# A change to a kernel

A Trainium2 kernel in raw Bass. Each change is traced through the code before it is run; then its result is given, and at the end why.

## The inputs

The reference program's inputs, by name, type and shape:

~~~text
x: float32 [16, 64, 512]
ctx_2048: float32 [16, 1601, 512]
L0_xattn_conv_w: float32 [64, 64]
L0_xattn_conv_b: float32 [64]
L0_xattn_bn_gamma: float32 [64]
L0_xattn_bn_beta: float32 [64]
L0_attn_Wq: float32 [512, 512]
L0_attn_Wk: float32 [512, 512]
L0_attn_Wv: float32 [512, 512]
L0_attn_Wo: float32 [512, 512]
L0_ffn_w1: float32 [2048, 512]
L0_ffn_g1: float32 [512]
L0_ffn_w2: float32 [512, 2048]
L0_ffn_g2: float32 [2048]
L1_xattn_decay: float32 []
L1_xattn_W_in: float32 [512, 512]
L1_xattn_b_in: float32 [512]
L1_xattn_W_out: float32 [512, 512]
L1_xattn_b_out: float32 [512]
L1_xattn_gamma: float32 [512]
L1_xattn_beta: float32 [512]
L1_attn_Wq: float32 [512, 512]
L1_attn_Wk: float32 [128, 512]
L1_attn_Wv: float32 [128, 512]
L1_attn_Wo: float32 [512, 512]
L1_ffn_gate_w: float32 [8, 512]
L1_ffn_gate_b: float32 [8]
L1_ffn_W1: float32 [8, 256, 512]
L1_ffn_W2: float32 [8, 512, 256]
L1_ffn_W3: float32 [8, 256, 512]
L1_ffn_Ws1: float32 [256, 512]
L1_ffn_Ws2: float32 [512, 256]
L1_ffn_Ws3: float32 [256, 512]
~~~

## The kernel

This version passes the check below. Parts that the changes do not touch are left out, as marked.

~~~python
import concourse.bass as bass
from concourse import mybir
from contextlib import ExitStack
F32 = mybir.dt.float32
F32R = mybir.dt.float32r
BF16 = mybir.dt.bfloat16
ALU = mybir.AluOpType
ACT = mybir.ActivationFunctionType
AX = mybir.AxisListType
P = 128
B, T, D = 16, 64, 512
NP = B // 2
KC = D // P
M = 1601
MF = M // P
ML = M - MF * P
# ... lines 17 to 25 left out
    def sb(self, name, shape, dt=F32):
        return self.ctx.enter_context(self.nc.sbuf_tensor(f"{self.name}_{name}", shape, dt))
    def ps(self, name, shape, dt=F32):
        return self.ctx.enter_context(self.nc.psum_tensor(f"{self.name}_{name}", shape, dt))
    def sem(self, name):
        self.sems.append(self.nc.alloc_semaphore(name=f"{self.name}_{name}"))
        return self.sems[-1]
# ... lines 33 to 38 left out
        self.eng, self.sem, self.n = eng, sem, 0
    def link(self, ins):
        self.n += 1
        ins.then_inc(self.sem, 1)
        self.eng.wait_ge(self.sem, self.n)
def bc(ap, *shape):
    return ap.to_broadcast(list(shape))
class Norm:
# ... lines 47 to 77 left out
    def vector_copy(self, nc, dve, p):
        cols = slice(p * P, (p + 1) * P)
        bank = self.ring[p % 2][:].rearrange("p (k n) -> p k n", k=KC)
# ... lines 81 to 111 left out
class Ternary:
    HC, PC = 4096, 1024
# ... lines 114 to 117 left out
        self.src = [w[n].rearrange("p a n -> p (a n)") for n in ("f1", "f2")]
        self.w1, self.w2 = ph.sb("w1", [P, KC, F], BF16), ph.sb("w2", [P, F // P, D], BF16)
        self.sums = ph.sb("sums", [P, 2, 4])
        self.part, self.total = ph.sb("part", [P, 2]), ph.sb("total", [P, 2])
        self.scale = ph.sb("scale", [P, 2, 2])
        self.sign = ph.sb("sign", [P, F // P])
    def scratch(self, ph):
        self.raw = ph.sb("tern_raw", [P, 2, self.HC])
# ... lines 126 to 151 left out
    def all_partitions(self, nc, pool, m):
        pool.wait_ge(self.s_part, m + 1)
        nc.gpsimd.partition_all_reduce(self.total[:, m:m + 1], self.part[:, m:m + 1], P,
                                       bass.bass_isa.ReduceOp.add).then_inc(self.s_tot, 1)
    def set_scale(self, nc, dve, m):
# ... lines 157 to 161 left out
        nc.vector.reciprocal(c[:, 1:2], c[:, 0:1]).then_inc(self.s_sc, 1)
        dve.wait_ge(self.s_sc, 2 * m + 2)
        if m == 1:
# ... lines 165 to 167 left out
            nc.vector.tensor_scalar(self.sign[:], self.sign[:], 1.0, c[:, 1:2], ALU.subtract, ALU.mult).then_inc(self.s_sgn, 1)
            dve.wait_ge(self.s_sgn, 2)
    def clip(self, nc, dve, n):
        i, j = n // 4, n % 4
        out, src = self.piece[:, n % 2, :], self.raw[:, i % 2, j * self.PC:(j + 1) * self.PC]
# ... lines 173 to 183 left out
        nc.vector.tensor_scalar(out, out, -1.0, ROUND, ALU.max, ALU.add).then_inc(self.s_clip, 1)
    def finish(self, nc, act, n):
# ... lines 186 to 189 left out
        nc.scalar.activation(dst[:, c:c + self.PC], self.piece[:, n % 2, :], ACT.Copy, bias=-ROUND).then_inc(self.s_w, 1)
def constants(nc, g):
    ph = Phase(nc, "const")
    made, used = ph.sem("made"), ph.sem("zeroed")
    with nc.Block() as block:
        @block.gpsimd
        def _(pool):
            pool.memset(g.ident[:], 0.0).then_inc(used, 1)
            pool.memset(g.identb[:], 0.0).then_inc(used, 1)
            pool.memset(g.flip[:], 0.0).then_inc(used, 1)
            pool.memset(g.causal[:], 0.0).then_inc(used, 1)
# ... lines 201 to 218 left out
def phase_a(nc, g, w):
    ph = Phase(nc, "a")
    sb, ps, sem = ph.sb, ph.ps, ph.sem
# ... lines 222 to 248 left out
    s_x, s_cw = sem("x"), sem("weights")
# ... lines 250 to 256 left out
    s_en, s_mx, s_exp, s_cws, s_a2p, s_a2 = (sem(n) for n in ("energy", "max", "exp", "cws", "a2_psum", "a2"))
    s_out, s_oc, s_bp, s_bn, s_y, s_xy = (sem(n) for n in ("out_psum", "out_read", "bn_psum", "bn_coef", "y", "x_added"))
# ... lines 259 to 304 left out
    with nc.Block() as block:
        @block.sync
        def _(sp):
# ... lines 308 to 312 left out
            for q in range(NP):
                sp.dma_start(g.X[:, q, :], xv[:, q, :]).then_inc(s_x, 16)
# ... lines 315 to 329 left out
        def _(pool):
            for n, src in enumerate((w["conv_b"], w["bn_gamma"], w["bn_beta"])):
                for h in range(2):
                    pool.dma_start(vec[h * T:(h + 1) * T, n:n + 1], src.rearrange("(c o) -> c o", o=1)).then_inc(s_cw, 16)
            pool.dma_start(vec[:, 3:4], w["decay"].to_broadcast([P, 1])).then_inc(s_d, 16)
# ... lines 335 to 341 left out
            for p in range(NP):
                pool.wait_ge(s_xn, p + 1)
                pool.tensor_tensor(g.X[:, p, :], g.X[:, p, :], xn[:, p % 2, :], ALU.add).then_inc(s_xt, 1)
                pool.tensor_scalar(xt[:, p, :], xn[:, p % 2, :], vec[:, 0:1], None, ALU.subtract).then_inc(s_xt, 1)
            for p in range(NP):
                pool.wait_ge(s_y, p + 1)
                pool.tensor_tensor(g.X[:, p, :], g.X[:, p, :], y[:, p % 2, :], ALU.add).then_inc(s_xy, 1)
            pool.wait_ge(s_xy, NP)
        @block.vector
        def _(dve):
            ch = Chain(dve, s_dch)
            dve.wait_ge(s_x, NP * 16)
            for p in range(NP):
                nc.vector.bn_stats(st[:, p, :], g.X[:, p, :]).then_inc(s_stat, 1)
# ... lines 356 to 359 left out
            nc.vector.tensor_scalar(sd[:], mv[:, :, 1], LN_EPS, None, ALU.add).then_inc(s_stat, 1)
            dve.wait_ge(s_sd, 1)
            ch.link(nc.vector.reciprocal(rstd[:], sd[:]))
            for p in range(NP):
# ... lines 364 to 366 left out
                nc.vector.tensor_scalar(xn[:, p % 2, :], g.X[:, p, :], mv[:, p, 0:1], rstd[:, p:p + 1],
                                        ALU.subtract, ALU.mult).then_inc(s_xn, 1)
# ... lines 369 to 374 left out
            nc.vector.tensor_reduce(g.wtot[:], wrow[:, T - 1:], AX.X, ALU.add).then_inc(s_wr, 1)
# ... lines 376 to 384 left out
            def take_out(p, h):
                dve.wait_ge(s_out, 2 * p + h + 1)
                rows = slice(h * T, (h + 1) * T)
                r = T * (1 - h)
                nc.vector.tensor_tensor(xt[rows, p, :], xt[rows, p, :], out[h][rows, :], ALU.subtract).then_inc(s_oc, 1)
# ... lines 390 to 392 left out
            def soft_max(p):
                dve.wait_ge(s_en, p + 1)
                if p >= 1:
                    dve.wait_ge(s_exp, p)
                nc.vector.tensor_reduce(nmax[:], en[:, 0:M], AX.X, ALU.max, negate=True).then_inc(s_mx, 1)
                dve.wait_ge(s_exp, p + 1)
# ... lines 399 to 402 left out
            def take_a2(p):
                for c in range(5):
                    n = 3 if c < 4 else 1
                    rows = P if c < 4 else ML
                    dve.wait_ge(s_a2p, 5 * p + c + 1)
                    bank = en[:, 512 * c:512 * c + 390] if c < 4 else ring[0][0:ML, 0:130]
# ... lines 409 to 422 left out
            for what in order_of("dve"):
                if what[0] == "T":
                    _, b, c, k = what
# ... lines 426 to 433 left out
            dve.wait_ge(s_oc, 2 * NP)
# ... lines 435 to 439 left out
            nc.vector.tensor_tensor(bn[:, 1:2], bn[:, 1:2], bn[:, 2:3], ALU.add).then_inc(s_bn, 1)
# ... lines 441 to 444 left out
            nc.vector.tensor_scalar(bn[:, 8:9], bn[:, 7:8], LN_EPS, None, ALU.add).then_inc(s_ev, 1)
# ... lines 446 to 449 left out
            nc.vector.tensor_tensor(bn[:, 13:14], vec[:, 2:3], bn[:, 12:13], ALU.subtract).then_inc(s_bn, 1)
# ... lines 451 to 454 left out
        def _(act):
            act.wait_ge(s_stat, 2 * NP + 1)
            nc.scalar.activation(sd[:], sd[:], ACT.Sqrt).then_inc(s_sd, 1)
            for p in range(NP):
                act.wait_ge(s_xnt, p + 1)
                nc.scalar.activation(xnT[:, :, p * P:(p + 1) * P], ring[p % 2][:].rearrange("p (k n) -> p k n", k=KC),
                                     ACT.Copy).then_inc(s_xnc, 1)
            act.wait_ge(s_d, 16)
            nc.scalar.activation(kk[:, 0:1], vec[:, 3:4], ACT.Exp, scale=-1.0).then_inc(s_k, 1)
            n = 0
            for what in order_of("act"):
                if what[0] == "T":
                    _, b, c, k = what
                    act.wait_ge(s_t[0], n + 1)
                    nc.scalar.activation(ctT[:, (4 * b + c) % 2, k, 0:chunk_cols(c)], ring[0][:, 0:chunk_cols(c)],
                                         ACT.Copy).then_inc(s_tc[0], 1)
                    n += 1
                else:
                    p = what[1]
                    act.wait_ge(s_mx, p + 1)
                    if p >= 1:
                        act.wait_ge(s_a2p, 5 * p)
                    nc.scalar.activation(E[:], en[:, 0:M], ACT.Exp, bias=nmax[:, 0:1], accum_out=rsum[:, 0:1])\
                        .then_inc(s_exp, 1)
# ... lines 479 to 487 left out
        def _(pe):
# ... lines 489 to 507 left out
            for s in pe_order():
                if s[0] == "T":
                    _, b, c, k = s
# ... lines 511 to 526 left out
                elif s[0] == "E":
                    _, b, c, k = s
# ... lines 529 to 538 left out
                elif s[0] == "O":
                    _, b, i = s
                    p, h = b // 2, b % 2
                    if i == 0:
                        pe.wait_ge(s_a2, 5 * (p + 1))
                        if p >= 1:
                            pe.wait_ge(s_oc, b - 1)
                            pe.wait_ge(s_ws, b - 1)
                    rows = P if i < MF else ML
# ... lines 548 to 552 left out
                elif s[0] == "A":
                    p = s[1]
                    pe.wait_ge(s_cws, p + 1)
                    for c in range(5):
                        if c == 4:
                            pe.wait_ge(s_tc[0], nt[0])
                        for j in range(3 if c < 4 else 1):
                            rows = P if c < 4 else ML
# ... lines 561 to 568 left out
def phase_b(nc, g, w, tern):
    ph = Phase(nc, "b")
    sb, ps, sem = ph.sb, ph.ps, ph.sem
# ... lines 572 to 587 left out
    s_qv, s_qvc, s_kp, s_kc, s_op = (sem(n) for n in ("qv_psum", "qv", "k_psum", "k", "out_psum"))
    s_sc, s_mx, s_nm, s_exp = sem("scores"), sem("max"), sem("nmax"), sem("exp")
    s_wt, s_wtc, s_av, s_ri, s_at, s_x = sem("wT_psum"), sem("wT"), sem("av_psum"), sem("rinv"), sem("aT"), sem("x")
    U = 2 * EC
    with nc.Block() as block:
        @block.sync
        def _(sp):
# ... lines 595 to 600 left out
        def _(pool):
# ... lines 602 to 604 left out
        def _(dve):
            def add_out(p):
                dve.wait_ge(s_op, p + 1)
                nc.vector.tensor_tensor(g.X[:, p, :], g.X[:, p, :], proj[1][:], ALU.add).then_inc(s_x, 1)
                dve.wait_ge(s_x, p + 1)
                nc.vector.bn_stats(g.st[:, p, :], g.X[:, p, :])
            norm.vector(nc, dve)
            for u in range(NP * U + 2):
# ... lines 613 to 618 left out
                if u < NP * U:
                    dve.wait_ge(s_sc, u + 1)
                    if u >= 4:
                        dve.wait_ge(s_exp, u - 3)
                    nc.vector.tensor_reduce(nmax[:, u % 4:u % 4 + 1], sc[u % 2][:], AX.X, ALU.max, negate=True)\
                        .then_inc(s_mx, 1)
                    dve.wait_ge(s_mx, u + 1)
# ... lines 626 to 628 left out
                if v >= 0:
                    p, h, e = v // U, v % U // EC, v % EC
                    dve.wait_ge(s_exp, v + 1)
                    nc.vector.reciprocal(rinv[:, v % 4:v % 4 + 1], rsum[:, v % 4:v % 4 + 1]).then_inc(s_ri, 1)
# ... lines 633 to 639 left out
            dve.wait_ge(s_x, NP)
        @block.scalar
        def _(act):
            def copy_proj(p):
                act.wait_ge(s_qv, 2 * p + 1)
                nc.scalar.activation(qk[:, p % 2, 0, :], proj[0][:], ACT.Copy).then_inc(s_qvc, 1)
                act.wait_ge(s_kp, p + 1)
                nc.scalar.activation(qk[:, p % 2, 1, :], proj[1][:], ACT.Copy).then_inc(s_kc, 1)
                act.wait_ge(s_qv, 2 * p + 2)
                nc.scalar.activation(vT[:, p % 2].rearrange("p k n -> p (k n)"), proj[0][:], ACT.Copy).then_inc(s_qvc, 1)
            norm.scalar(nc, act)
            copy_proj(0)
            for u in range(NP * U + 1):
                if u < NP * U:
# ... lines 654 to 658 left out
                    nc.scalar.activation(wts[:, u % 2, :], sc[u % 2][:], ACT.Exp, bias=nmax[:, u % 4:u % 4 + 1],
                                         scale=0.25, accum_out=rsum[:, u % 4:u % 4 + 1]).then_inc(s_exp, 1)
# ... lines 661 to 674 left out
        def _(pe):
            norm.tensor(nc, pe)
            xT = norm.xnT
            def project(p):
                tok = slice(p * P, (p + 1) * P)
                for j, n in enumerate("qkv"):
                    if p == 0:
                        pe.wait_ge(s_w[j], 16)
                    if n != "k" and 2 * p + j // 2 >= 1:
                        pe.wait_ge(s_qvc, 2 * p + j // 2)
                    if n == "k" and p >= 1:
                        pe.wait_ge(s_kc, p)
                        if p >= 2:
                            pe.wait_ge(s_x, p - 1)
                    if n != "v":
                        for k in range(KC):
                            last = nc.tensor.matmul(proj[j][:], xT[:, k, tok], wt[n][:, k, :],
                                                    start=(k == 0), stop=(k == KC - 1))
                        last.then_inc(s_qv if n == "q" else s_kp, 1)
                    else:
                        for f in range(KC):
                            for k in range(KC):
                                last = nc.tensor.matmul(proj[0][:, f * P:(f + 1) * P], wt["v"][:, k, f * P:(f + 1) * P],
                                                        xT[:, k, tok], start=(k == 0), stop=(k == KC - 1))
                        last.then_inc(s_qv, 1)
            def project_out(p):
# ... lines 701 to 703 left out
                if p + 1 < NP:
                    pe.wait_ge(s_kc, p + 2)
# ... lines 706 to 709 left out
            def scores(u):
                p, h, e = u // U, u % U // EC, u % EC
                if u % U == 0:
                    pe.wait_ge(s_qvc, 2 * (p + 1))
                    pe.wait_ge(s_kc, p + 1)
                if u >= 2:
                    pe.wait_ge(s_exp, u - 1)
                rows = slice(h * T, (h + 1) * T)
                nc.tensor.matmul(sc[u % 2][:], qk[rows, p % 2, 0, e * P:(e + 1) * P], qk[rows, p % 2, 1, :],
                                 start=True, stop=True).then_inc(s_sc, 1)
            def transposes(u):
                pe.wait_ge(s_exp, u + 1)
# ... lines 722 to 737 left out
            for u in range(NP * U + 1):
                if u + 1 < NP * U:
                    if (u + 1) % U == U // 2 and (u + 1) // U + 1 < NP:
                        project((u + 1) // U + 1)
# ... lines 742 to 750 left out
def phase_c(nc, g, w, tern):
    ph = Phase(nc, "c")
    w1, w2 = tern.w1, tern.w2
    sb, ps, sem = ph.sb, ph.ps, ph.sem
# ... lines 755 to 770 left out
    s_h, s_r, s_h2, s_ss2, s_rms2, s_hq, s_ht, s_hc, s_y, s_x = (
        sem(n) for n in ("h_psum", "relu", "square", "h_sq", "h_rms", "hq", "hqT_psum", "hqT", "y_psum", "x"))
    with nc.Block() as block:
        @block.sync
        def _(sp):
            sp.dma_start(g1[:], w["g1"].to_broadcast([P, D])).then_inc(s_g, 16)
            sp.dma_start(g2[:], w["g2"].to_broadcast([P, F])).then_inc(s_g, 16)
        @block.vector
        def _(dve):
            ch = Chain(dve, s_d)
            V = nc.vector
            def quant_x(p):
                c, r = c1[:, p % 2, :], xr[:, p % 2, :]
                dve.wait_ge(s_rms, p + 1)
                ch.link(V.reciprocal(c[:, 3:4], c[:, 2:3]))
                ch.link(V.scalar_tensor_tensor(r, norm.xn[:, p, :], c[:, 3:4], g1[:], ALU.mult, ALU.mult))
                ch.link(V.tensor_reduce(c[:, 4:5], r, AX.X, ALU.max, apply_absolute_value=True))
                ch.link(V.tensor_scalar(c[:, 4:5], c[:, 4:5], 1e-5, 1.0 / 127.0, ALU.max, ALU.mult))
                ch.link(V.reciprocal(c[:, 5:6], c[:, 4:5]))
                ch.link(V.tensor_scalar(r, r, c[:, 5:6], 127.0, ALU.mult, ALU.min))
                ch.link(V.tensor_scalar(r, r, -128.0, ROUND, ALU.max, ALU.add))
# ... lines 792 to 794 left out
                ch.link(V.tensor_tensor(c[:, 6:7], c[:, 4:5], tern.scale[:, 0, 0:1], ALU.mult))
                V.tensor_scalar(xq[:, p % 2, :], r, ROUND, None, ALU.subtract).then_inc(s_xq, 1)
            def quant_h(p):
# ... lines 798 to 800 left out
                ch.link(V.tensor_tensor_reduce(out=h, in0=h, in1=g2[:], scale=1.0, scalar=0.0, op0=ALU.mult, op1=ALU.max,
                                               accum_out=d[:, 4:5]))
                dve.wait_ge(s_rms2, p + 1)
                ch.link(V.reciprocal(d[:, 3:4], d[:, 2:3]))
                ch.link(V.tensor_scalar(d[:, 4:5], d[:, 4:5], d[:, 3:4], 1e-5, ALU.mult, ALU.max))
                ch.link(V.tensor_scalar(d[:, 4:5], d[:, 4:5], 1.0 / 127.0, None, ALU.mult))
                ch.link(V.reciprocal(d[:, 5:6], d[:, 4:5]))
                ch.link(V.tensor_tensor(d[:, 5:6], d[:, 5:6], d[:, 3:4], ALU.mult))
                ch.link(V.tensor_scalar(h, h, d[:, 5:6], 127.0, ALU.mult, ALU.min))
                ch.link(V.tensor_scalar(h, h, -128.0, ROUND, ALU.max, ALU.add))
                if p >= 2:
                    dve.wait_ge(s_ht, 2 * (p - 1))
                ch.link(V.tensor_tensor(d[:, 6:7], d[:, 4:5], tern.scale[:, 1, 0:1], ALU.mult))
                V.tensor_scalar(hq[:, p % 2, :], h, ROUND, None, ALU.subtract).then_inc(s_hq, 1)
            def add_y(p):
                dve.wait_ge(s_y, p + 1)
                V.scalar_tensor_tensor(g.X[:, p, :], yo[p % 2][:], c2[:, p % 2, 6:7], g.X[:, p, :], ALU.mult, ALU.add)\
                    .then_inc(s_x, 1)
                dve.wait_ge(s_x, p + 1)
                V.bn_stats(g.st[:, p, :], g.X[:, p, :])
# ... lines 821 to 833 left out
            dve.wait_ge(s_x, NP)
        @block.scalar
        def _(act):
            A = nc.scalar
            def square_x(p):
# ... lines 839 to 843 left out
                A.activation(junkx[:], norm.xn[:, p, :], ACT.Square, accum_out=c1[:, p % 2, 0:1]).then_inc(s_ss, 1)
                act.wait_ge(s_ss, p + 1)
                A.activation(c1[:, p % 2, 2:3], c1[:, p % 2, 0:1], ACT.Sqrt, scale=1.0 / D, bias=eps[:, 0:1]).then_inc(s_rms, 1)
            def copy_x(p):
# ... lines 848 to 850 left out
                A.activation(xqT[:, p % 2].rearrange("p k n -> p (k n)"), tr[0][:, 0:512], ACT.Copy).then_inc(s_xc, 1)
            def square_h(p):
                if p >= 2:
                    act.wait_ge(s_hq, p - 1)
                for q in range(4):
                    act.wait_ge(s_h, 4 * p + q + 1)
                    A.activation(hh[:, p % 2, q * 512:(q + 1) * 512], pre[q][:], ACT.Relu, scale=c1[:, p % 2, 6:7])\
                        .then_inc(s_r, 1)
                act.wait_ge(s_r, 4 * (p + 1))
                A.activation(hh[:, p % 2, :], hh[:, p % 2, :], ACT.Square).then_inc(s_h2, 1)
# ... lines 861 to 863 left out
                if p >= 2:
                    act.wait_ge(s_x, p - 1)
                A.activation(junkh[:], hh[:, p % 2, :], ACT.Square, accum_out=c2[:, p % 2, 0:1]).then_inc(s_ss2, 1)
                act.wait_ge(s_ss2, p + 1)
                A.activation(c2[:, p % 2, 2:3], c2[:, p % 2, 0:1], ACT.Sqrt, scale=1.0 / F, bias=eps[:, 0:1]).then_inc(s_rms2, 1)
            def copy_h(p):
                for q in range(2):
# ... lines 871 to 873 left out
                    A.activation(hqT[:, p % 2, 8 * q:8 * q + 8, :].rearrange("p k n -> p (k n)"), tr[1 - q][:],
                                 ACT.Copy).then_inc(s_hc, 1)
# ... lines 876 to 880 left out
            A.activation(g2[:], g2[:], ACT.Abs).then_inc(s_ga, 1)
# ... lines 882 to 893 left out
        def _(pe):
            def first(p):
# ... lines 896 to 900 left out
                for k in range(KC):
                    last = nc.tensor.transpose(tr[0][:, k * P:(k + 1) * P], xq[:, p % 2, k * P:(k + 1) * P], g.identb[:])
# ... lines 903 to 911 left out
            def second(p):
# ... lines 913 to 915 left out
                for q in range(2):
                    for k in range(8):
                        last = nc.tensor.transpose(tr[1 - q][:, k * P:(k + 1) * P],
                                                   hq[:, p % 2, (8 * q + k) * P:(8 * q + k + 1) * P], g.identb[:])
                    last.then_inc(s_ht, 1)
                if p >= 2:
                    pe.wait_ge(s_x, p - 1)
# ... lines 923 to 935 left out
def phase_d(nc, g, w):
    ph = Phase(nc, "d")
    sb, ps, sem = ph.sb, ph.ps, ph.sem
# ... lines 939 to 944 left out
    sm = sb("sm", [B, D])
# ... lines 946 to 957 left out
        sem(n) for n in ("dve_chain", "wsT_psum", "wsT", "sT_psum", "sT", "summary_psum", "summary", "broadcast", "y"))
    s_st, s_sd, s_z, s_xb, s_x = (sem(n) for n in ("stats2", "sd2", "z", "x_beta", "x"))
    with nc.Block() as block:
        @block.sync
        def _(sp):
# ... lines 963 to 965 left out
            sp.dma_start(b_out[:], w["b_out"].to_broadcast([B, D])).then_inc(s_c, 16)
            sp.dma_start(gam[:], w["ln_gamma"].to_broadcast([P, D])).then_inc(s_c, 16)
            sp.dma_start(bet[:], w["ln_beta"].to_broadcast([P, D])).then_inc(s_c, 16)
        @block.gpsimd
        def _(pool):
# ... lines 971 to 978 left out
            for p in range(NP):
                pool.wait_ge(norm.s_xn, p + 1)
                pool.tensor_tensor(g.X[:, p, :], g.X[:, p, :], bet[:], ALU.add).then_inc(s_xb, 1)
        @block.vector
        def _(dve):
            ch = Chain(dve, s_d)
            V = nc.vector
            def add_z(p):
                dve.wait_ge(s_z, p + 1)
                dve.wait_ge(s_xb, p + 1)
                V.scalar_tensor_tensor(g.X[:, p, :], yy[:, p, :], rstd[:, p:p + 1], g.X[:, p, :], ALU.mult, ALU.add)\
                    .then_inc(s_x, 1)
# ... lines 991 to 996 left out
            for k in range(KC):
                V.tensor_scalar(sT[:, k, :], srow[:, k * B:(k + 1) * B], 1.0 / M, bs[:, k:k + 1], ALU.mult, ALU.add)\
                    .then_inc(s_sc, 1)
            dve.wait_ge(s_m, 1)
            V.tensor_tensor(sm[:], small[0:B, :], b_out[:], ALU.add).then_inc(s_mc, 1)
            for p in range(NP):
                dve.wait_ge(s_sb, p + 1)
                dve.wait_ge(norm.s_xn, NP)
                V.tensor_tensor(yy[:, p, :], norm.xn[:, p, :], smb[p % 2][:], ALU.add).then_inc(s_y, 1)
# ... lines 1006 to 1011 left out
            V.tensor_scalar(sd[:], mv[:, :, 1], LN_EPS, None, ALU.add).then_inc(s_st, 1)
            dve.wait_ge(s_sd, 1)
            ch.link(V.reciprocal(rstd[:], sd[:]))
            for p in range(NP):
                V.scalar_tensor_tensor(yy[:, p, :], yy[:, p, :], mv[:, p, 0:1], gam[:], ALU.subtract, ALU.mult).then_inc(s_z, 1)
                if p >= 1:
                    add_z(p - 1)
                if p >= 2:
                    dve.wait_ge(s_x, p - 1)
                    V.bn_stats(g.st[:, p - 2, :], g.X[:, p - 2, :])
            add_z(NP - 1)
            for p in range(NP - 2, NP):
                dve.wait_ge(s_x, p + 1)
                V.bn_stats(g.st[:, p, :], g.X[:, p, :])
        @block.scalar
        def _(act):
# ... lines 1028 to 1031 left out
        def _(pe):
# ... lines 1033 to 1045 left out
                last = nc.tensor.matmul(small[0:B, :], sT[:, e, :], wout[:, e, :], start=(e == 0), stop=(e == KC - 1))
            last.then_inc(s_m, 1)
            pe.wait_ge(s_mc, 1)
            pe.wait_ge(s_sel, 1)
            for p in range(NP):
                if p >= 2:
                    pe.wait_ge(s_y, p - 1)
                nc.tensor.matmul(smb[p % 2][:], sel[:, p * P:(p + 1) * P], sm[:], start=True, stop=True).then_inc(s_sb, 1)
    ph.close()
def phase_e(nc, g, w):
    ph = Phase(nc, "e")
    sb, ps, sem = ph.sb, ph.ps, ph.sem
    wqkv = sb("wqkv", [P, KC, 768])
    wo = sb("wo", [P, KC, D])
    rope = sb("rope", [P, 3, 8])
# ... lines 1061 to 1069 stand in the diff
    mx, sm = sb("mx", [P, 2, 32]), sb("sm", [P, 2, 32])
    pq, pk = ps("q", [P, 512]), ps("kv", [P, 512])
    ring = [ps(f"ring{i}", [P, 512]) for i in range(2)]
    pS = ps("Sp", [P, 4, 512])
# ... lines 1074 to 1083 stand in the diff
        def _(sp):
            sp.dma_start(wqkv[:], w["wqkv"]).then_inc(s_w, 16)
            sp.dma_start(wo[:], w["wo1"]).then_inc(s_wo, 16)
            sp.dma_start(rope[:], w["rope"]).then_inc(s_rope, 16)
        @block.gpsimd
        def _(pool):
            pool.memset(vb[:], 0.0).then_inc(s_z, 1)
            pool.memset(mask2[:], 0.0).then_inc(s_m0, 1)
            pool.wait_ge(s_m0, 1)
            for n in range(8):
                col = mask2[:, n % 2:n % 2 + 1]
                pool.affine_select(out=col, in_=col, compare_op=ALU.is_ge, fill=1.0, base=16 * n - 1,
                                   pattern=[[0, 1]], channel_multiplier=-1).then_inc(s_m, 1)
                pool.wait_ge(s_m, 2 * n + 1)
                pool.affine_select(out=col, in_=col, compare_op=ALU.is_ge, fill=0.0, base=16 * n + 15,
                                   pattern=[[0, 1]], channel_multiplier=-1).then_inc(s_m, 1)
                pool.wait_ge(s_m, 2 * n + 2)
        @block.vector
        def _(dve):
            ch = Chain(dve, s_d)
# ... lines 1104 to 1115 stand in the diff
                        V.tensor_tensor(o[:, :, :, c], x[:, :, :, c],
# ... lines 1117 to 1177 stand in the diff
            A = nc.scalar
            def copy_q(p):
# ... lines 1180 to 1194 stand in the diff
                    act.wait_ge(s_t, 4 * p + r + 1)
                    A.activation(wT[:, i, r, :], ring[r % 2][:], ACT.Copy).then_inc(s_tc, 1)
# ... lines 1197 to 1210 stand in the diff
                        last = nc.tensor.matmul(dst, norm.xnT[:, k, tok], wqkv[:, k, c0:c0 + n],
                                                start=(k == 0), stop=(k == KC - 1))
# ... lines 1213 to 1218 stand in the diff
                    last = nc.tensor.transpose(ring[0][:, j * P:(j + 1) * P], qr[:, p % 2, j * P:(j + 1) * P], g.ident[:])
                last.then_inc(s_qt, 1)
                nc.tensor.transpose(ring[1][:, 0:P], qr[:, p % 2, 512:640], g.ident[:]).then_inc(s_kt, 1)
            def score(p):
                i = p % 2
                pe.wait_ge(s_qc, p + 1)
# ... lines 1225 to 1243 stand in the diff
                        pe.wait_ge((s_qc, s_kc)[r], (p + 2) * (r + 1))
                    for c in range(4):
                        a = S[:, i, r, 2 * c:2 * c + 2, :].rearrange("p a s -> p (a s)")
# ... lines 1247 to 1273 stand in the diff
    sb, ps, sem = ph.sb, ph.ps, ph.sem
    NE, NX, IC = 8, 9, 2
    EW = 2 * KC * 256 + IC * D
    raw = sb("raw", [P, 2, EW])
    wh, wl = sb("wh", [P, 2, EW], F32R), sb("wl", [P, 2, EW], F32R)
    graw = sb("graw", [P, KC, NE])
    gh, gl = sb("gh", [P, KC, NE], F32R), sb("gl", [P, KC, NE], F32R)
    gb = sb("gb", [P, NE])
    sc, bi, oh, tt = (sb(n, [P, NP, NE]) for n in ("sc", "bi", "oh", "tt"))
    dw = sb("dw", [P, NP, NX])
    i8 = sb("i8", [P, NE])
    m8 = sb("m8", [P, NP])
    sa = sb("sa", [P, 2, 512])
    hp = sb("hp", [P, 2, 512])
    hh, hl = sb("hh", [P, 2, IC, 512], F32R), sb("hl", [P, 2, IC, 512], F32R)
    pa = [ps(f"a{i}", [P, 512]) for i in range(2)]
    pb = [ps(f"b{i}", [P, 512]) for i in range(2)]
    py = [ps(f"y{i}", [P, 512]) for i in range(4)]
    norm = Norm(ph, g, pa, split=True)
    s_raw = [sem(f"raw{i}") for i in range(2)]
# ... lines 1294 to 1296 left out
    s_a, s_b, s_sa, s_hp, s_hh, s_hl, s_y, s_x = (
        sem(n) for n in ("a_psum", "b_psum", "silu", "product", "h_high", "h_low", "y_psum", "x"))
    NU = NX * 2 * IC
    with nc.Block() as block:
        @block.sync
        def _(sp):
            sp.dma_start(graw[:], w["gate"]).then_inc(s_gw, 16)
            sp.dma_start(gb[:], w["gate_b"].to_broadcast([P, NE])).then_inc(s_gw, 16)
            for e in range(NX):
# ... lines 1306 to 1308 left out
                for src, c in ((w["m1"], 0), (w["m3"], KC * 256), (w["m2"], 2 * KC * 256)):
                    v = src[e].rearrange("p a n -> p (a n)")
                    sp.dma_start(raw[:, e % 2, c:c + v.shape[1]], v).then_inc(s_raw[e % 2], 16)
        @block.vector
        def _(dve):
            ch = Chain(dve, s_d)
            V = nc.vector
            def low_weights(e):
# ... lines 1317 to 1319 left out
                V.tensor_tensor(wl[:, e % 2, :], raw[:, e % 2, :], wh[:, e % 2, :].bitcast(F32), ALU.subtract).then_inc(s_wl, 1)
            def gate():
                def per_tile(ap):
                    return ap.rearrange("p (a o) -> p a o", o=1).to_broadcast([P, NP, NE])
                def per_expert(ap):
                    return ap.rearrange("p (o e) -> p o e", o=1).to_broadcast([P, NP, NE])
# ... lines 1326 to 1330 left out
                ch.link(V.tensor_reduce(m8[:], lg, AX.X, ALU.max))
                V.tensor_tensor(sc[:], lg, per_tile(m8[:]), ALU.subtract).then_inc(s_ls, 1)
                dve.wait_ge(s_le, 1)
                ch.link(V.tensor_reduce(m8[:], sc[:], AX.X, ALU.add))
                ch.link(V.reciprocal(m8[:], m8[:]))
                ch.link(V.tensor_tensor(sc[:], sc[:], per_tile(m8[:]), ALU.mult))
                ch.link(V.tensor_tensor(bi[:], sc[:], per_expert(gb[:]), ALU.add))
                for r in range(2):
                    ch.link(V.tensor_reduce(m8[:], bi[:], AX.X, ALU.max))
                    ch.link(V.tensor_tensor(tt[:], bi[:], per_tile(m8[:]), ALU.is_equal))
                    ch.link(V.tensor_tensor(tt[:], tt[:], per_expert(i8[:]), ALU.mult))
                    ch.link(V.tensor_reduce(m8[:], tt[:], AX.X, ALU.min))
                    ch.link(V.tensor_tensor(oh[:], per_expert(i8[:]), per_tile(m8[:]), ALU.is_equal))
                    if r == 0:
                        ch.link(V.tensor_tensor(dw[:, :, 0:NE], oh[:], sc[:], ALU.mult))
                        ch.link(V.tensor_scalar(tt[:], oh[:], NEG, None, ALU.mult))
                        ch.link(V.tensor_tensor(bi[:], bi[:], tt[:], ALU.add))
                    else:
                        ch.link(V.tensor_tensor(tt[:], oh[:], sc[:], ALU.mult))
                        ch.link(V.tensor_tensor(dw[:, :, 0:NE], dw[:, :, 0:NE], tt[:], ALU.add))
            def add_y(j):
                e, h = j // 2, j % 2
                for t in range(4):
                    p = 4 * h + t
                    dve.wait_ge(s_y, 4 * j + t + 1)
                    V.scalar_tensor_tensor(g.X[:, p, :], py[t][:], dw[:, p, e:e + 1], g.X[:, p, :], ALU.mult, ALU.add)\
                        .then_inc(s_x, 1)
            dve.wait_ge(s_gw, 32)
            dve.wait_ge(s_gh, 1)
            V.tensor_tensor(gl[:], graw[:], gh[:].bitcast(F32), ALU.subtract).then_inc(s_gl, 1)
# ... lines 1361 to 1363 left out
            for u in range(NU):
# ... lines 1365 to 1373 left out
                V.tensor_tensor(hl[:, j % 2, c, :], hp[:, u % 2, :], hh[:, j % 2, c, :].bitcast(F32), ALU.subtract)\
# ... lines 1375 to 1378 left out
            dve.wait_ge(s_x, 8 * NX)
        @block.scalar
        def _(act):
            A = nc.scalar
            def high_weights(e):
# ... lines 1384 to 1386 left out
                A.activation(wh[:, e % 2, :], raw[:, e % 2, :], ACT.Copy).then_inc(s_wh, 1)
            act.wait_ge(s_gw, 32)
            A.activation(gh[:], graw[:], ACT.Copy).then_inc(s_gh, 1)
# ... lines 1390 to 1392 left out
            A.activation(sc[:], sc[:], ACT.Exp).then_inc(s_le, 1)
            for u in range(NU + 1):
                if u < NU:
# ... lines 1396 to 1398 left out
                    A.activation(sa[:, u % 2, :], pa[u % 2][:], ACT.Silu).then_inc(s_sa, 1)
                    if u % 4 == 1 and u // 4 + 1 < NX:
                        high_weights(u // 4 + 1)
                if u >= 1:
# ... lines 1403 to 1407 left out
                    A.activation(hh[:, j % 2, c, :], hp[:, v % 2, :], ACT.Copy).then_inc(s_hh, 1)
        @block.tensor
        def _(pe):
# ... lines 1411 to 1417 left out
            def up(u):
# ... lines 1419 to 1423 left out
                tok = slice(512 * h, 512 * h + 512)
# ... lines 1425 to 1433 left out
            def down(j):
                e, h = j // 2, j % 2
                pe.wait_ge(s_hl, IC * (j + 1))
                for t in range(4):
                    if j >= 1:
                        pe.wait_ge(s_x, 4 * (j - 1) + t + 1)
                    parts = []
                    for c in range(IC):
                        c0 = 2 * KC * 256 + c * D
                        cols = slice(t * P, (t + 1) * P)
# ... lines 1444 to 1448 left out
            for p in range(NP):
                tok = slice(p * P, (p + 1) * P)
# ... lines 1451 to 1489 left out
def store(nc, g, out, done):
    with nc.Block() as block:
        @block.sync
        def _(sp):
            sp.dma_start(out.rearrange("(a b) t n -> (b t) a n", b=2), g.X[:]).then_inc(done, 16)
            sp.wait_ge(done, 16)
def build(nc, w, out):
    with ExitStack() as mem:
        def sb(name, shape, dt=F32):
            return mem.enter_context(nc.sbuf_tensor(name, shape, dt))
        g = Shared()
        g.X = sb("X", [P, NP, D])
        g.ws = sb("ws", [B, D])
        g.ident, g.identb = sb("ident", [P, P]), sb("identb", [P, P], BF16)
        g.st = sb("st", [P, NP, 6])
        g.flip, g.halves = sb("flip", [P, P]), sb("halves", [P, P])
        g.causal, g.ones, g.wtot = sb("causal", [P, T]), sb("ones", [P, 1]), sb("wtot", [P, 1])
# ... lines 1507 to 1534 left out
~~~

## The check

Each version is built for the chip and then run in the instruction-level simulator with its race detector on. The run must end, and the outputs must be finite and agree with the reference within bounds. A version can fail by a data race, a semaphore race, a deadlock, NaN or inf, wrong values, a read of memory that it has not written, or a refusal by the build. The simulator fills memory that was never written with NaN and refuses most reads of bytes that still belong to an earlier tile.

## Change 1, to the kernel above

~~~diff
--- before.py
+++ after.py
@@ -1061,9 +1061,11 @@
     mask2 = sb("mask2", [P, 2])
     qr = sb("qr", [P, 2, 640])
     rt = sb("rt", [P, 640])
+    raw = sb("raw", [P, 2, 768])
+    causb = sb("causb", [P, 8, T], BF16)
     qT = sb("qT", [P, 2, 2, 4, T])
     kb = sb("kb", [P, 2, 2, 2, T])
-    vb = sb("vb", [P, 2, 2, 4, 32])
+    vb = sb("vb", [P, 3, 2, 4, 32])
     S = sb("S", [P, 2, 4, 8, T])
     wT = sb("wT", [P, 2, 4, 512])
     oT = sb("oT", [P, 2, 4, P])
@@ -1074,10 +1076,9 @@
     norm = Norm(ph, g, ring)
     s_w, s_wo, s_rope, s_m0, s_m = sem("wqkv"), sem("wo"), sem("rope"), sem("mask_zero"), sem("mask")
     s_d, s_z = sem("dve_chain"), sem("vb_zero")
-    s_pj, s_pr, s_v, s_qr, s_qt, s_qc = (sem(n) for n in ("proj_psum", "proj_read", "v", "rotated", "qkT_psum", "qkT"))
+    s_pj, s_pq, s_pkv, s_v, s_qr, s_qt, s_qc = (sem(n) for n in ("proj_psum", "q_read", "kv_read", "v", "rotated", "qkT_psum", "qkT"))
     s_kt, s_kc, s_rot = sem("kT_psum"), sem("kT"), sem("rotate_parts")
-    s_S, s_Sr, s_mx, s_sub, s_exp, s_sum, s_nrm = (
-        sem(n) for n in ("S_psum", "S_read", "max", "shifted", "exp", "sums", "weights"))
+    s_cb, s_S, s_sub, s_exp, s_nrm = (sem(n) for n in ("causal_bf16", "S_psum", "shifted", "exp", "weights"))
     s_t, s_tc, s_o, s_oc, s_y, s_x = (sem(n) for n in ("wT_psum", "wT", "out_psum", "out", "y_psum", "x"))
     with nc.Block() as block:
         @block.sync
@@ -1104,12 +1105,12 @@
             V = nc.vector
             def rotate(p):
                 i = p % 2
-                dve.wait_ge(s_pj, 2 * p + 2)
+                dve.wait_ge(s_pkv, p + 1)
                 if p >= 2:
                     dve.wait_ge(s_kt, p - 1)
-                for src, off, n in ((pq[:], 0, 512), (pk[:, 0:128], 512, 128)):
+                for off, n in ((0, 512), (512, 128)):
                     h = n // 16
-                    x = src.rearrange("p (h i c) -> p h i c", i=8, c=2)
+                    x = raw[:, i, off:off + n].rearrange("p (h i c) -> p h i c", i=8, c=2)
                     o = qr[:, i, off:off + n].rearrange("p (h i c) -> p h i c", i=8, c=2)
                     r = rt[:, off:off + n].rearrange("p (h i c) -> p h i c", i=8, c=2)
                     for c in range(2):
@@ -1117,61 +1118,69 @@
                                         rope[:, 0:1, :].to_broadcast([P, h, 8]), ALU.mult).then_inc(s_rot, 1)
                         V.tensor_tensor(r[:, :, :, c], x[:, :, :, 1 - c],
                                         rope[:, 2 - c:3 - c, :].to_broadcast([P, h, 8]), ALU.mult).then_inc(s_rot, 1)
+                v = raw[:, i, 640:768].rearrange("p (r g d) -> p r g d", g=2, d=16)
+                if p >= 3:
+                    dve.wait_ge(s_o, p - 2)
+                for b in range(2):
+                    for gg in range(2):
+                        V.tensor_copy(vb[gg * T:(gg + 1) * T, p % 3, b, :, gg * 16:gg * 16 + 16],
+                                      v[b * T:(b + 1) * T, :, gg, :]).then_inc(s_v, 1)
                 dve.wait_ge(s_rot, 8 * (p + 1))
                 V.tensor_tensor(qr[:, i, :], qr[:, i, :], rt[:], ALU.add).then_inc(s_qr, 1)
-                v = pk[:, 128:256].rearrange("p (r g d) -> p r g d", g=2, d=16)
-                if p >= 2:
-                    dve.wait_ge(s_o, p - 1)
-                for b in range(2):
-                    for gg in range(2):
-                        V.tensor_copy(vb[gg * T:(gg + 1) * T, i, b, :, gg * 16:gg * 16 + 16],
-                                      v[b * T:(b + 1) * T, :, gg, :]).then_inc(s_v, 1)
             def keys(p):
                 i = p % 2
                 dve.wait_ge(s_kt, p + 1)
                 for gg in range(2):
                     V.tensor_scalar(kb[:, i, :, gg, :], ring[1][:, 0:P].rearrange("p (b t) -> p b t", b=2),
                                     mask2[:, gg:gg + 1], None, ALU.mult).then_inc(s_kc, 1)
+            def half(p, h):
+                i, hr = p % 2, slice(2 * h, 2 * h + 2)
+                return (S[:, i, hr].rearrange("p r a s -> p (r a) s"), mx[:, i, 16 * h:16 * h + 16],
+                        sm[:, i, 16 * h:16 * h + 16], pS[:, hr, :].rearrange("p r (a s) -> p (r a) s", s=T))
             def weights(p):
-                i = p % 2
                 if p >= 2:
                     dve.wait_ge(s_t, 4 * (p - 1))
-                for r in range(4):
-                    dve.wait_ge(s_S, 4 * p + r + 1)
-                    V.tensor_tensor(S[:, i, r], pS[:, r, :].rearrange("p (a s) -> p a s", s=T),
-                                    g.causal[:].rearrange("p (o s) -> p o s", o=1).to_broadcast([P, 8, T]), ALU.add)\
-                        .then_inc(s_Sr, 1)
-                dve.wait_ge(s_Sr, 4 * (p + 1))
-                ch.link(V.tensor_reduce(mx[:, i, :], S[:, i].rearrange("p r a s -> p (r a) s"), AX.X, ALU.max))
-                V.tensor_tensor(S[:, i].rearrange("p r a s -> p (r a) s"), S[:, i].rearrange("p r a s -> p (r a) s"),
-                                mx[:, i, :].rearrange("p (a o) -> p a o", o=1).to_broadcast([P, 32, T]), ALU.subtract)\
-                    .then_inc(s_sub, 1)
+                for h in range(2):
+                    Sv, m, _, bank = half(p, h)
+                    dve.wait_ge(s_S, 4 * p + 2 * h + 2)
+                    ch.link(V.tensor_reduce(m, bank, AX.X, ALU.max))
+                    V.tensor_tensor(Sv, bank, m.rearrange("p (a o) -> p a o", o=1).to_broadcast([P, 16, T]), ALU.subtract)\
+                        .then_inc(s_sub, 1)
             def normalise(p):
-                i = p % 2
-                dve.wait_ge(s_exp, p + 1)
-                Sv = S[:, i].rearrange("p r a s -> p (r a) s")
-                ch.link(V.tensor_reduce(sm[:, i, :], Sv, AX.X, ALU.add))
-                ch.link(V.reciprocal(sm[:, i, :], sm[:, i, :]))
-                V.tensor_tensor(Sv, Sv, sm[:, i, :].rearrange("p (a o) -> p a o", o=1).to_broadcast([P, 32, T]), ALU.mult)\
-                    .then_inc(s_nrm, 1)
+                for h in range(2):
+                    Sv, _, z, _ = half(p, h)
+                    dve.wait_ge(s_exp, 2 * p + h + 1)
+                    ch.link(V.tensor_reduce(z, Sv, AX.X, ALU.add))
+                    ch.link(V.reciprocal(z, z))
+                    V.tensor_tensor(Sv, Sv, z.rearrange("p (a o) -> p a o", o=1).to_broadcast([P, 16, T]), ALU.mult)\
+                        .then_inc(s_nrm, 1)
             def add_y(p):
                 dve.wait_ge(s_y, p + 1)
                 V.tensor_tensor(g.X[:, p, :], g.X[:, p, :], pq[:], ALU.add).then_inc(s_x, 1)
                 dve.wait_ge(s_x, p + 1)
                 V.bn_stats(g.st[:, p, :], g.X[:, p, :])
             norm.vector(nc, dve)
+            V.tensor_copy(causb[:], g.causal[:].rearrange("p (o s) -> p o s", o=1).to_broadcast([P, 8, T]))\
+                .then_inc(s_cb, 1)
             dve.wait_ge(s_rope, 16)
             dve.wait_ge(s_z, 1)
             dve.wait_ge(s_m, 16)
             rotate(0)
             keys(0)
-            for p in range(NP):
-                weights(p)
+            rotate(1)
+            weights(0)
+            keys(1)
+            normalise(0)
+            for p in range(NP):
                 if p + 1 < NP:
-                    rotate(p + 1)
-                    keys(p + 1)
-                normalise(p)
+                    weights(p + 1)
+                if p + 2 < NP:
+                    rotate(p + 2)
+                if p + 1 < NP:
+                    normalise(p + 1)
                 add_y(p)
+                if p + 2 < NP:
+                    keys(p + 2)
             dve.wait_ge(s_x, NP)
         @block.scalar
         def _(act):
@@ -1180,15 +1189,30 @@
                 act.wait_ge(s_qt, p + 1)
                 A.activation(qT[:, p % 2].rearrange("p b j t -> p j b t"), ring[0][:].rearrange("p (j b t) -> p j b t", j=4, b=2),
                              ACT.Copy).then_inc(s_qc, 1)
+            def unload(p):
+                act.wait_ge(s_pj, 2 * p + 2)
+                if p >= 2:
+                    act.wait_ge(s_rot, 8 * (p - 1))
+                    act.wait_ge(s_v, 4 * (p - 1))
+                A.activation(raw[:, p % 2, 0:512], pq[:], ACT.Copy).then_inc(s_pq, 1)
+                A.activation(raw[:, p % 2, 512:768], pk[:, 0:256], ACT.Copy).then_inc(s_pkv, 1)
+            def exponentials(p):
+                for h in range(2):
+                    v = S[:, p % 2, 2 * h:2 * h + 2].rearrange("p r a s -> p (r a s)")
+                    act.wait_ge(s_sub, 2 * p + h + 1)
+                    A.activation(v, v, ACT.Exp, scale=0.25).then_inc(s_exp, 1)
             norm.scalar(nc, act)
+            unload(0)
+            unload(1)
             copy_q(0)
+            copy_q(1)
+            exponentials(0)
             for p in range(NP):
                 i = p % 2
-                act.wait_ge(s_sub, p + 1)
-                A.activation(S[:, i].rearrange("p r a s -> p (r a s)"), S[:, i].rearrange("p r a s -> p (r a s)"),
-                             ACT.Exp, scale=0.25).then_inc(s_exp, 1)
                 if p + 1 < NP:
-                    copy_q(p + 1)
+                    exponentials(p + 1)
+                if p + 2 < NP:
+                    unload(p + 2)
                 if p >= 2:
                     act.wait_ge(s_o, p - 1)
                 for r in range(4):
@@ -1197,14 +1221,19 @@
                 act.wait_ge(s_o, p + 1)
                 A.activation(oT[:, i].rearrange("p j (b t) -> p b j t", b=2), pk[:].rearrange("p (b j t) -> p b j t", b=2, j=4),
                              ACT.Copy).then_inc(s_oc, 1)
+                if p + 2 < NP:
+                    copy_q(p + 2)
         @block.tensor
         def _(pe):
             def project(p):
                 if p == 0:
                     pe.wait_ge(s_w, 16)
-                if p >= 2:
-                    pe.wait_ge(s_x, p - 1)
-                    pe.wait_ge(s_oc, p - 1)
+                if p >= 1:
+                    pe.wait_ge(s_pq, p)
+                    pe.wait_ge(s_pkv, p)
+                if p >= 3:
+                    pe.wait_ge(s_x, p - 2)
+                    pe.wait_ge(s_oc, p - 2)
                 tok = slice(p * P, (p + 1) * P)
                 for dst, c0, n in ((pq[:], 0, 512), (pk[:, 0:256], 512, 256)):
                     for k in range(KC):
@@ -1213,6 +1242,9 @@
                     last.then_inc(s_pj, 1)
             def transpose_qk(p):
                 pe.wait_ge(s_qr, p + 1)
+                if p == 1:
+                    pe.wait_ge(s_qc, 1)
+                    pe.wait_ge(s_kc, 2)
                 if p >= 2:
                     pe.wait_ge(s_tc, 4 * (p - 1))
                 for j in range(4):
@@ -1225,19 +1257,22 @@
                 pe.wait_ge(s_kc, 2 * (p + 1))
                 for r in range(4):
                     if p >= 1:
-                        pe.wait_ge(s_Sr, 4 * (p - 1) + r + 1)
+                        pe.wait_ge(s_sub, 2 * (p - 1) + r // 2 + 1)
+                    nc.tensor.matmul(pS[:, r, :], g.identb[:], causb[:].rearrange("p a s -> p (a s)"), start=True, stop=False)
                     rows = slice(32 * r, 32 * r + 32)
                     for b in range(2):
                         for jj in range(2):
                             c = (2 * b + jj) * P
                             last = nc.tensor.matmul(pS[:, r, c:c + P],
                                                     qT[rows, i, b, 2 * jj:2 * jj + 2, :].rearrange("p j t -> p (j t)"),
-                                                    kb[rows, i, b].rearrange("p g t -> p (g t)"), start=True, stop=True)
+                                                    kb[rows, i, b].rearrange("p g t -> p (g t)"), start=False,
+                                                    stop=(b == 1 and jj == 1))
                     last.then_inc(s_S, 1)
             def attend(p):
                 i = p % 2
-                pe.wait_ge(s_nrm, p + 1)
                 for r in range(4):
+                    if r % 2 == 0:
+                        pe.wait_ge(s_nrm, 2 * p + r // 2 + 1)
                     if 4 * p + r >= 2:
                         pe.wait_ge(s_tc, max(4 * p + r - 1, 1))
                     if r < 2 and p + 1 < NP:
@@ -1247,27 +1282,37 @@
                         last = nc.tensor.transpose(ring[r % 2][:, c * P:(c + 1) * P], a, g.ident[:])
                     last.then_inc(s_t, 1)
                 pe.wait_ge(s_tc, 4 * (p + 1))
-                pe.wait_ge(s_v, 4 * min(p + 2, NP))
+                pe.wait_ge(s_v, 4 * (p + 1))
+                pe.wait_ge(s_pkv, min(p + 3, NP))
+                pe.wait_ge(s_pq, min(p + 3, NP))
                 for r in range(4):
                     for b in range(2):
-                        last = nc.tensor.matmul(pk[32 * r:32 * r + 32, 256 * b:256 * b + 256], vb[:, i, b, r, :],
+                        last = nc.tensor.matmul(pk[32 * r:32 * r + 32, 256 * b:256 * b + 256], vb[:, p % 3, b, r, :],
                                                 wT[:, i, r, 256 * b:256 * b + 256], start=True, stop=True)
                 last.then_inc(s_o, 1)
                 pe.wait_ge(s_oc, p + 1)
                 if p == 0:
                     pe.wait_ge(s_wo, 16)
+                else:
+                    pe.wait_ge(s_x, p)
                 for j in range(4):
                     last = nc.tensor.matmul(pq[:], oT[:, i, j, :], wo[:, j, :], start=(j == 0), stop=(j == 3))
                 last.then_inc(s_y, 1)
             norm.tensor(nc, pe)
             project(0)
+            project(1)
             transpose_qk(0)
-            for p in range(NP):
-                score(p)
+            pe.wait_ge(s_cb, 1)
+            score(0)
+            transpose_qk(1)
+            for p in range(NP):
                 if p + 1 < NP:
-                    project(p + 1)
-                    transpose_qk(p + 1)
+                    score(p + 1)
+                if p + 2 < NP:
+                    project(p + 2)
                 attend(p)
+                if p + 2 < NP:
+                    transpose_qk(p + 2)
     ph.close()
 def phase_f(nc, g, w):
     ph = Phase(nc, "f")
~~~

### Trace

1. The hunks in order.
 - Allocations: new `raw` [P,2,768] fp32 and `causb` [P,8,T] BF16. `vb` grows from two slots to three.
 - Semaphores: `s_pr`, `s_Sr`, `s_mx` and `s_sum` go; `s_pq`, `s_pkv` and `s_cb` come.
 - `rotate`: reads `raw` instead of `pq`/`pk`, and the `vb` copies move ahead of the `s_rot` wait with slot `p % 3`.
 - `half`, `weights`, `normalise`: work on two halves, reading `pS` directly, without the mask add.
 - DVE order: `causb` copy, then a pipeline two tiles deep.
 - ACT: `unload` and `exponentials` are added, and `copy_q` moves to the end of the trip.
 - PE: new waits in `project` and `transpose_qk`; `score` starts each bank with an identity matmul; `attend` waits per half; the order is two deep.

2. Names and space. The first tuple has seven targets and seven names, the second five and five. No visible line of the phase uses a removed name. Growth is 6144 + 1024 + 1024 = 8192 bytes per partition. The visible phase E buffers come to about 82 KB, but the total including `Norm` cannot be formed. PSUM stays at `pq`, `pk`, two rings and four banks of `pS`, which is eight.

3. Are the new operands written before use? `pool.memset(vb[:], 0.0)` covers all three slots, and DVE waits `s_z` before `rotate(0)`. `causb` is filled from `g.causal`, and PE runs `pe.wait_ge(s_cb, 1)` before `score(0)`. `g.identb` comes from `constants`; its remaining construction lines are left out. `raw` is written 0:512 and 512:768, and read at 0:512, 512:640 and 640:768. All bytes are covered.

4. Does the bias matmul give the old sum? `start=True` writes all 512 columns of bank `r` on 128 partitions, clearing the bits and then setting them. The PSUM page of the Trainium skill says a later matmul without the first flag adds where the bit is set. The four K=32 matmuls with `start=False` write columns 0, 128, 256 and 384, so each adds exactly once. identbᵀ·causb is `causb`, the same broadcast over eight groups of `T` as before. Masked entries need only be very negative, so bf16 rounding is harmless, and an unmasked 0 is exact. Both operands of the bias matmul are bf16, both of the score matmuls are fp32, and the output is fp32.

5. Is the single `stop` a problem? Columns 0 to 383 get their last write with `stop=False`. The same page states that the last flag has no observable effect. The bias matmul spans all four row groups and the next spans only group `r`, which it overlaps. The groups `r` use different banks, so no two separate 32-row tiles meet in one bank.

6. `pS` against DVE. `weights` half h waits `s_S >= 4p+2h+2`, so banks 2h and 2h+1 are finished. The reduce is linked, then the subtract increments `s_sub`. `score(p)` bank r waits `2(p-1)+r//2+1`: for p=1, r=1 it needs 1 and for r=2 it needs 2. Both are the half that reads that bank. The subtract has one PSUM input and one SBUF input, which is legal. The merge of (r a) has strides 512 and 8·64, so the view is regular.

7. `pq` and `pk` writers: project 0, 1, 2, attend 0, project 3, attend 1, and so on.
 - `project(1)` and `project(2)` wait 1 and 2 on both unload counts.
 - `attend(0)` waits 3 on both, so `unload(2)` has read them.
 - `project(3)` waits `s_x >= 1` and `s_oc >= 1`, which cover the readers of attend 0.
 - `project(7)`, in trip 5, waits `s_x >= 5` and `s_oc >= 5`, and attend 4 was the last writer.
 - `attend(6)` waits 8 on the unloads. Its `pk` predecessor was read, since attend 5 itself waited `s_oc >= 6`, and its `pq` write waits `s_x >= 6`. `attend(7)` waits 7.
 No overwrite is left open.

8. `raw`: `rotate(p)` waits only `s_pkv`, though columns 0:512 are signalled by `s_pq`. Can the first copy be unfinished? Both are ACT instructions, the `s_pq` one first and twice as long. The skill calls the ScalarE queue strict FIFO with no reordering, but it also says back-to-back ACTIVATEs overlap by about 93 ns. The earlier one enters and leaves the pipe first, so its data precede the later completion under that pipeline. A detector that refuses in-order completion would object here; the page does not describe one. The overwrite side is explicit: `unload(2)` waits `s_rot >= 8` and `s_v >= 4`, all reads by `rotate(0)`; `unload(7)` waits 48 and 24, through `rotate(5)`.

9. `vb`: `rotate(3)` writes slot 0 after `s_o >= 1`, and attend 0 was its reader. `rotate(7)` writes slot 1 after `s_o >= 5`, and attend 4 was its reader. `attend(p)` waits `s_v >= 4(p+1)`. The moved copies do not depend on the rotation sum.

10. Rings. `transpose_qk(1)` waits `s_qc >= 1` and `s_kc >= 2`. In `attend(0)`, r=0 waits `s_qc >= 2` and r=1 waits `s_kc >= 4`, so tile 1's transposes have been read. `transpose_qk(2)` waits `s_tc >= 4`. `attend(1)` waits `s_qc >= 3` and `s_kc >= 6`, supplied at the end of trip 0. For p=7 the guard drops these waits, and keys 7 and query 7 were already read: `score(7)` waited both.

11. `qT`, `kb`, `S`, `wT`, `oT`. `copy_q(p+2)` and `keys(p+2)` wait for transposes issued after `attend(p)`, itself after `score(p)`; the skill states that matmuls complete in program order. `weights(q)` waits `s_t >= 4(q-1)`, so attend q-2 has read that `S` slot. The `wT` wait `s_o >= p-1` is unchanged. `oT` slot p%2 is rewritten after `s_o >= p+1`, which follows the output matmul of p-2 on PE. `attend` waits `s_nrm` 2p+1 and 2p+2, one per normalised half.

12. Deadlock, first trips. `project(0)`, `unload(0)`, `project(1)`, `unload(1)`; `rotate(0)`, transposes 0, `keys(0)` with `copy_q(0)`; `score(0)`; `rotate(1)`, transposes 1, `copy_q(1)`; `weights(0)`, `keys(1)`, `exponentials(0)`, `normalise(0)`. DVE reaches `rotate(1)` without needing `score(0)`, so nothing loops.
 Trip 0: `score(1)` has q1, k1 and `s_sub`. `weights(1)` feeds `exponentials(1)`, `project(2)` feeds `unload(2)`, and that feeds `rotate(2)`. `attend(0)` needs `s_pkv >= 3` and ACT's ring copies, which follow `unload(2)` on ACT. `add_y(0)` then releases, and transposes 2 serve `keys(2)` and `copy_q(2)`.
 Trip 3: `project(5)` needs `s_x >= 3` and `s_oc >= 3`, both from trip 2. `weights(4)` needs `s_t >= 12`, attend 2. It closes.
 Trip 6: `weights(7)` and `score(7)` run, no project 8; attend 6 waits 8 unloads, and eight exist. Trip 7 has only attend, copies and `add_y`.

13. Same-engine reuse on DVE. `rt` is rewritten by `rotate(1)` after `keys(0)` waited `s_kt`, which follows `s_qr`. Each half's reduce and reciprocal is linked, and the subtract reads a linked maximum. `qr` is protected by `s_kt >= p-1`.

14. Weighing. No count, slot or bank disagrees. The riskiest new access is `rotate` reading `raw[:, i, 0:512]` under `dve.wait_ge(s_pkv, p + 1)`, closed by ScalarE's ordered pipeline. Next is the mixed bf16/fp32 accumulation in `pS`, closed by `start=True` over the whole bank. The left-out lines of `Norm` and `constants` are outside the change. The forecast is a pass.

Verdict before the run: it passes the check (chance of passing: 83 in 100).

### Result

The version passed the check.

## Why change 1 passed

A near version failed with a data race:

~~~text
PsumBankConflict: PSUM bank conflict (core 0): PE WRITE(e_q) and the earlier DVE READ(e_q) both use PSUM bank 0, partitions 0-31, and nothing orders them: the earlier instruction is DVE instruction #1255 and engine PE is only synchronized with DVE instructions through #1254.
Prior Instruction I-8145 : DVE TensorTensor wait:S[e_y_psum]>=7 out=[dt.float32@X_set+3072:[[4096, 128], [1, 512]]] in=[dt.float32@X_set+3072:[[4096, 128], [1, 512]], dt.float32@e_q_set:[[512, 128], [1, 512]]] op=AluOpType.add  update:S[e_x]++1
[cut]
~~~

From that version to this one:

~~~diff
--- before.py
+++ after.py
@@ -1294,4 +1294,6 @@
                 if p == 0:
                     pe.wait_ge(s_wo, 16)
+                else:
+                    pe.wait_ge(s_x, p)
                 for j in range(4):
                     last = nc.tensor.matmul(pq[:], oT[:, i, j, :], wo[:, j, :], start=(j == 0), stop=(j == 3))
~~~

The weakest place is the last write to `pq`. DVE runs `normalise(p + 1)` before `add_y(p)`, so the `s_nrm` waits in `attend(7)` (15, then 16) prove `normalise(7)` finished, but not `add_y(6)`, the next DVE work. No `project` or `score` stands in trip 7. The waits on `s_oc`, `s_tc`, `s_v`, `s_pkv` and `s_pq` do not cover that read either.

Without `pe.wait_ge(s_x, p)` the near version fails on this pair. The DVE TensorTensor waits `S[e_y_psum]>=7` and writes `X_set+3072`, which is 6 × 512, so it is `add_y(6)`. PE is synchronised only through #1254, the instruction before it, and its write to `e_q` is likely the output matmul of `attend(7)`. With the line, PE waits `s_x >= 7`, the increment of that read.

Earlier trips had other cover. `project(p+2)` waits `s_x >= p` for p = 1 to 5. `attend(6)` follows `score(7)`, whose `s_kc >= 16` comes from `keys(7)`, after `add_y(5)`.

The rule comes from the message: a PE write and a DVE read of one bank and 32-partition quadrant (here bank 0, partitions 0-31) need an ordering. The Trainium skill's PSUM page says such an overlap raises `PSUM_COLLISION` on the chip. Chip run: not run.

The trace in hindsight. The forecast was right. Step 7 decided it: "its `pq` write waits `s_x >= 6`. `attend(7)` waits 7" names the count that closes the real risk. It did not show that this wait alone orders trip 7, and step 14 ranked the `raw` read as riskiest instead.



Step 8 rested on a guess: strict FIFO on ScalarE does not by itself state completion order. The pass shows that the checker accepts `s_pkv` alone for both copies; it settles nothing about the chip. Step 4 rested on left-out lines for the mask values in `g.causal` and the identity in `g.identb`; the pass settles them within the check's bounds. Step 2 left the space total open, and the build accepted it.

To carry over. When a software pipeline is deepened and a PSUM bank is shared by projection and output, trace the final trip with its guarded calls removed, and check that the last bank write waits on the reader's own semaphore, or on compute work that the reader's engine issues after the read, rather than on work that the reader's engine issues earlier.
